# A change to a kernel

A Trainium2 kernel in raw Bass. Each change is traced through the code before it is run; then its result is given, and at the end why.

## The inputs

From the reference program:

~~~python
kernel_name = 'mk_flamingo_gated_d2_seqx_r8_1ddd31'
~~~

The reference program's inputs, by name, type and shape:

~~~text
x: float32 [8, 256, 256]
ctx_2048: float32 [8, 64, 256]
mask_1xSxS2_ff0: float32 [1, 256, 64]
g_xattn: float32 [2]
g_ffn: float32 [2]
L0_xattn_Wq: float32 [256, 2048]
L0_xattn_bq: float32 [2048]
L0_xattn_Wk: float32 [256, 512]
L0_xattn_bk: float32 [512]
L0_xattn_Wv: float32 [256, 512]
L0_xattn_bv: float32 [512]
L0_xattn_Wo: float32 [2048, 256]
L0_xattn_qn_w: float32 [128]
L0_xattn_kn_w: float32 [128]
L0_ffn_wq: float32 [256, 2048]
L0_ffn_bq: float32 [2048]
L0_ffn_wk: float32 [256, 2048]
L0_ffn_bk: float32 [2048]
L0_ffn_wv: float32 [256, 2048]
L0_ffn_bv: float32 [2048]
L0_ffn_wo: float32 [2048, 256]
L0_ffn_bo: float32 [256]
L0_ffn_ln1_w: float32 [256]
L0_ffn_ln1_b: float32 [256]
L0_ffn_ln2_w: float32 [256]
L0_ffn_ln2_b: float32 [256]
L0_ffn_w_gate: float32 [256, 4]
L0_ffn_we1: float32 [4, 256, 256]
L0_ffn_be1: float32 [4, 256]
L0_ffn_we2: float32 [4, 256, 256]
L0_ffn_be2: float32 [4, 256]
L1_xattn_wq: float32 [256, 2048]
L1_xattn_wk: float32 [256, 512]
L1_xattn_wv: float32 [256, 512]
L1_xattn_wo: float32 [2048, 256]
L1_xattn_wk_ctx: float32 [256, 512]
L1_xattn_wv_ctx: float32 [256, 512]
L1_xattn_q_norm_w: float32 [128]
L1_xattn_k_norm_w: float32 [128]
L1_ffn_gate_w: float32 [704, 256]
L1_ffn_up_w: float32 [704, 256]
L1_ffn_down_w: float32 [256, 704]
L1_ffn_gate_s: float32 [704]
L1_ffn_up_s: float32 [704]
L1_ffn_down_s: float32 [256]
~~~

## The kernel

This version passes the check below. Parts that the changes do not touch are left out, as marked.

~~~python
from collections import namedtuple
from contextlib import ExitStack
import numpy as np
import concourse.bass as bass
from concourse import mybir
F32 = mybir.dt.float32
F32R = mybir.dt.float32r
ALU = mybir.AluOpType
ACT = mybir.ActivationFunctionType
AX = mybir.AxisListType
P = 128
B, S, D = 8, 256, 256
SC = 64
T = S // P
KD = D // P
HD = 128
NH, NKV = 16, 4
G = 4
HG = NH // G
GW = HG * HD
E = 4
NI = G * B
FM = 6
FW = FM * P
# ... lines 25 to 30 stand in the diff
RowNorm = namedtuple("RowNorm", "stats inverse rows turn")
def ds(i, n=1):
    return bass.ds(i, n)
def pos(n):
    return max(n, 0) if isinstance(n, int) else n
# ... lines 36 to 42 left out
def build(nc, d, out, spill, stop=99):
    ctx = ExitStack()
    with ctx:
# ... lines 46 to 55 left out
        def sb(name, shape, dt=F32, where=ctx):
            return where.enter_context(nc.sbuf_tensor(name, shape, dt))
        pA = psum("pA", [P, 2, 512])
        pT = psum("pT", [P, 2, 512])
        pS = psum("pS", [P, 2, 512])
        pO = psum("pO", [P, 512])
        pF = psum("pF", [P, 512])
        R = sb("R", [P, B * T, D])
        XTh = sb("XTh", [P, KD, B * S], F32R)
        XTl = sb("XTl", [P, KD, B * S], F32R)
        Wh = [sb(f"Wh{k}", [P, n], F32R) for k, n in enumerate((8 * CW_F0, WSLOT))]
        Wl = [sb(f"Wl{k}", [P, n], F32R) for k, n in enumerate((8 * CW_F0, WSLOT))]
# ... lines 68 to 93 left out
        def split(pool, raw_in, split_hi, split_done, cw, step, s, slot):
# ... lines 95 to 100 left out
            pool.tensor_tensor(Wl[slot][:, ds(col, cw)], raw, hi.bitcast(F32),
                               ALU.subtract).then_inc(split_done, 1)
# ... lines 103 to 116 left out
        before = sb("before", [P, E, E])
        def row_norm(name, scope, xn=None, first=0, keep=0):
# ... lines 119 to 195 left out
        def first_high(e, b, xa):
            e.activation(XTh[:, :, columns(b)], xa, ACT.Copy).then_inc(n1["hi"], 1)
# ... lines 198 to 205 left out
        def low_w(pool, split_hi, split_done, cw, step, s, slot):
            at = ds((step % 8) * cw, cw)
            pool.wait_ge(split_hi, step + 1)
            pool.tensor_tensor(Wl[slot][:, at], RAW[:, s, 0:cw], Wh[slot][:, at].bitcast(F32),
                               ALU.subtract).then_inc(split_done, 1)
        def three(e, o, ah, al, bh, bl, first, last):
            e.matmul(o, ah, bh, start=first, stop=False)
            e.matmul(o, ah, bl, start=False, stop=False)
            return e.matmul(o, al, bh, start=False, stop=last)
# ... lines 215 to 217 left out
        def folded(e, q, step, s):
# ... lines 219 to 221 left out
            e.tensor_tensor(RAW[:, s, 0:n], RAW[:, s, 0:n], q0[:, s, 0:n], ALU.subtract).then_inc(q["fold"], 1)
# ... lines 223 to 226 left out
        def folded_high(e, q, step, s, slot):
# ... lines 228 to 232 left out
            e.activation(Wh[slot][:, ds(c * CW_X0, CW_X0)], RAW[:, s, 0:CW_X0], ACT.Copy).then_inc(q["hi"], 1)
# ... lines 234 to 244 left out
        def first_stage(name, q, norm, xn, cT, wkv, kb, ss, KTh, KTl, VT, Ah, Al, bk, bv, wcol, mask):
# ... lines 246 to 280 left out
            def pe(e):
# ... lines 282 to 299 left out
                def weights_of(h):
# ... lines 301 to 303 left out
                    key_weights(e, 0, h, KTh, KTl, pT[:, h % 2, :]).then_inc(q["ap"], 1)
                def norm_tr(b):
                    e.wait_ge(q["one"], 1)
# ... lines 307 to 329 left out
            def act(e):
                def squares(c):
# ... lines 332 to 345 left out
                def take_keys(c):
                    e.wait_ge(q["t"], c + 1)
                    e.activation(KTh[:, :, c * P:(c + 1) * P], pT[:, c % 2, :].rearrange("p (h n) -> p h n", h=NKV),
                                 ACT.Copy, scale=wcol[:, 2:3]).then_inc(q["te"], 1)
                def weights_high(h):
                    e.wait_ge(q["ap"], h + 1)
                    e.activation(of_head(Ah, h), by_batch(pT[:, h % 2, :]), ACT.Copy).then_inc(q["ah"], 1)
                def high(b):
                    e.wait_ge(q["tr"], b + 1)
                    e.activation(XTh[:, :, columns(b)], halves_of(bank(b)), ACT.Copy).then_inc(q["nhi"], 1)
# ... lines 356 to 387 left out
            def dve(e):
# ... lines 389 to 398 left out
                def low(b):
                    e.wait_ge(q["nhi"], b + 1)
                    e.tensor_tensor(XTl[:, :, columns(b)], halves_of(bank(b)), XTh[:, :, columns(b)].bitcast(F32),
                                    ALU.subtract).then_inc(q["nlo"], 1)
                def keys_low(c):
                    e.wait_ge(q["te"], c + 1)
# ... lines 405 to 408 left out
                def weights_low(h):
                    e.wait_ge(q["ah"], h + 1)
                    e.tensor_tensor(of_head(Al, h), by_batch(pT[:, h % 2, :]), of_head(Ah, h).bitcast(F32),
                                    ALU.subtract).then_inc(q["al"], 1)
# ... lines 413 to 437 left out
            def pool(e):
                def inverse(c):
                    e.wait_ge(q["sq"], c + 1)
                    e.tensor_scalar(ss[:, c, :], ss[:, c, :], 1.0 / HD, 1e-6, ALU.mult, ALU.add).then_inc(q["p"], 1)
# ... lines 442 to 449 left out
                e.memset(xn[:, :, :, 0:1], 1.0).then_inc(q["one"], 1)
# ... lines 451 to 513 left out
        def cross_attention_0():
# ... lines 515 to 545 left out
            PT = sb("x0_PT", [P, 2, 2, S], F32, x0)
            VSh = sb("x0_VSh", [P, P], F32R, x0)
            VSl = sb("x0_VSl", [P, P], F32R, x0)
# ... lines 549 to 579 left out
            def pool(e):
                def vs(i):
# ... lines 582 to 586 left out
                    e.tensor_tensor(VSl[:, :], src, VSh[:, :].bitcast(F32), ALU.subtract).then_inc(q["vs"], 1)
# ... lines 588 to 720 left out
            def act(e):
# ... lines 722 to 726 left out
                def squares(i, s, t):
# ... lines 728 to 849 left out
        def self_attention(name, scope, w_here, cw_here, w_next, cw_next):
            NQ, NT = 6, 4
            SW, OFF, WID, MASK = 3 * P, (0, P), (P, S), (slice(P, S), slice(0, S))
# ... lines 853 to 857 left out
            qT = sb(name + "_qT", [P, 2, HG, S], F32, scope)
            kT = sb(name + "_kT", [P, 2, HG, S], F32, scope)
            V = sb(name + "_V", [P, 2, T, GW], F32, scope)
# ... lines 861 to 864 left out
            PT = sb(name + "_PT", [P, 2, SW], F32, scope)
            OTh = sb(name + "_OTh", [P, 2, HG, S], F32R, scope)
            OTl = sb(name + "_OTl", [P, 2, HG, S], F32R, scope)
# ... lines 868 to 878 left out
            turns = []
# ... lines 880 to 884 left out
            place = {x: c for c, x in enumerate(turns)}
            def at_p(i, h):
                return place["p", i, h]
# ... lines 888 to 901 left out
            def pe(e):
# ... lines 903 to 924 left out
                def p_tr(i, h):
                    c = at_p(i, h)
                    e.wait_ge(q["pn"], HG * i + h + 1)
                    e.wait_ge(q["te"], pos(c - 1))
# ... lines 929 to 932 left out
                def attend(i, h):
                    e.wait_ge(q["te"], at_p(i, h) + 1)
                    e.wait_ge(q["ot"], HG * i + h)
                    if h == 0:
                        e.wait_ge(q["taken"], NQ * i + NQ)
                    v = slice(h * HD, (h + 1) * HD)
                    e.matmul(pO[:, 0:S], V[:, i % 2, 0, v], PT[:, h % 2, 0:S], start=True, stop=False)
                    e.matmul(pO[:, P:S], V[:, i % 2, 1, v], PT[:, h % 2, S:S + P], start=False, stop=True
                             ).then_inc(q["pv"], 1)
                def out_proj(i, t):
                    g = i // 8
                    e.wait_ge(q["ot"], HG * i + HG)
# ... lines 945 to 953 left out
                def first_tr(b):
                    c = place["first", b]
                    e.wait_ge(q["te"], c - 1)
                    first_turn(e, b, xn1, pT[:, c % 2, :]).then_inc(q["tr"], 1)
                def norm_tr(b):
                    c = place["norm", b]
                    e.wait_ge(q["te"], c - 1)
                    norm.turn(e, b, pT[:, c % 2, :]).then_inc(q["tr"], 1)
                def logits(b):
                    c = place["gate", b]
                    e.wait_ge(q["te"], c)
# ... lines 965 to 982 left out
                for i in range(NI):
                    j, k = i + 1, i + 2
                    one, two = j < NI, k < NI
# ... lines 986 to 1034 left out
            def act(e):
# ... lines 1036 to 1050 left out
                def p_ev(i, h):
                    c = at_p(i, h)
                    e.wait_ge(q["tr"], c + 1)
                    e.wait_ge(q["pv"], pos(HG * i + h - 1))
                    e.activation(PT[:, h % 2, :], pT[:, c % 2, 0:SW], ACT.Copy).then_inc(q["te"], 1)
                def exp(i, h):
                    e.wait_ge(q["sct"], HG * i + h + 1)
                    for t in range(T):
                        x = PB[:, h, OFF[t]:OFF[t] + WID[t]]
                        ins = e.activation(x, x, ACT.Exp, scale=-1.0, bias=nm[:, h, t:t + 1],
                                           accum_out=sm[:, h, t:t + 1])
# ... lines 1062 to 1068 left out
                def o_ev(i, h):
                    e.wait_ge(q["pv"], HG * i + h + 1)
                    e.wait_ge(q["f"], pos(i - 1))
                    e.activation(OTh[:, i % 2, h, :], pO[:, 0:S], ACT.Copy).then_inc(q["oth"], 1)
                def first_ev(b):
# ... lines 1074 to 1076 left out
                    first_affine(e, xa1, pT[:, c % 2, :]).then_inc(q["te"], 1)
# ... lines 1078 to 1085 left out
                def norm_ev(b):
# ... lines 1087 to 1092 left out
                    ins.then_inc(q["te"], 1)
                def norm_high(b):
                    e.wait_ge(q["te"], place["norm", b] + 1)
                    e.activation(XTh[:, :, columns(b)], xa[:, b % 2], ACT.Copy).then_inc(q["nhi"], 1)
                def logits_ev(b):
                    c = place["gate", b]
                    e.wait_ge(q["tr"], c + 1)
                    e.activation(lgs[:, T * b:T * b + T, :], pT[:, c % 2, 0:T * E].rearrange("p (t e) -> p t e", t=T),
                                 ACT.Copy).then_inc(q["te"], 1)
# ... lines 1102 to 1111 left out
                for i in range(NI):
                    j, k = i + 1, i + 2
                    one, two = j < NI, k < NI
# ... lines 1115 to 1128 left out
                    if 1 <= i <= 4:
                        e.wait_ge(q["te"], place["first", i + 3] + 1)
# ... lines 1131 to 1161 left out
            def dve(e):
                e.wait_ge(q["const"], 96)
                def take(i, n):
# ... lines 1165 to 1173 left out
                    else:
# ... lines 1175 to 1177 left out
                        e.wait_ge(q["pv"], pos(HG * (i - 1)))
                        e.tensor_tensor(V[:, i % 2, n - 4, :], pA[:, n % 2, :], bv[:, g % 2, :], ALU.add
                                        ).then_inc(q["taken"], 1)
                def soft(i, h):
                    e.wait_ge(q["sc"], HG * i + h + 1)
                    if i:
                        e.wait_ge(q["tr"], at_p(i - 1, h) + 1)
# ... lines 1185 to 1194 left out
                def o_low(i, h):
                    e.wait_ge(q["oth"], HG * i + h + 1)
                    e.tensor_tensor(OTl[:, i % 2, h, :], pO[:, 0:S], OTh[:, i % 2, h, :].bitcast(F32),
                                    ALU.subtract).then_inc(q["ot"], 1)
# ... lines 1199 to 1223 left out
                def norm_rows(b):
                    if b >= 2:
                        e.wait_ge(q["tr"], place["norm", b - 2] + 1)
# ... lines 1227 to 1229 left out
                def norm_low(b):
                    e.wait_ge(q["nhi"], b + 1)
                    e.tensor_tensor(XTl[:, :, columns(b)], xa[:, b % 2], XTh[:, :, columns(b)].bitcast(F32),
                                    ALU.subtract).then_inc(q["nlo"], 1)
# ... lines 1234 to 1242 left out
                for i in range(NI):
                    j, k = i + 1, i + 2
                    one, two = j < NI, k < NI
# ... lines 1246 to 1259 left out
                    if i < 4:
                        if i:
                            e.wait_ge(q["tr"], place["first", i + 3] + 1)
# ... lines 1263 to 1269 left out
                    o_low(i, 2)
                    if i:
                        add_out(i - 1)
                    if one:
# ... lines 1274 to 1285 left out
                    if one:
# ... lines 1287 to 1289 left out
                    o_low(i, 3)
# ... lines 1291 to 1299 left out
            def pool(e):
                e.wait_ge(q["const"], 96)
                def rotate(i, n):
                    m, g = NT * i + n, i // 8
                    y = sw[:, n, :, :]
                    x = (kT if n % 2 else qT)[:, i % 2, 2 * (n // 2):2 * (n // 2) + 2, :]
# ... lines 1306 to 1325 left out
        def feed_up(e, i, m):
            c = FM * i + m
            e.wait_ge(ff_up["h"], pos(c - 1))
            for j, at in ((0, 0), (1, KD * FW)):
                o = pA[:, m % 2, j * S:(j + 1) * S]
                for k in range(KD):
                    w = slice(at + k * FW + m * P, at + k * FW + (m + 1) * P)
                    xh, xl = XTh[:, k, i * S:(i + 1) * S], XTl[:, k, i * S:(i + 1) * S]
                    e.matmul(o, Wh[1][:, w], xh, start=(k == 0), stop=False)
# ... lines 1335 to 1341 stand in the diff
            NU, NT = 3, 3
            WKV = KD * GW
            t2 = sb("x1_t2", [P, T, GW], F32, scope)
# ... lines 1345 to 1360 stand in the diff
                j = [i + 1] * (i + 1 < NI)
                turns += [("p", i, 0), ("p", i, 1)] + [("q", x, n) for x in j for n in (0, 1)] + [("p", i, 2)]
                turns += [("q", x, 2) for x in j] + [("norm", i - 26)] * (i >= 26) + [("p", i, 3)]
            place = {x: c for c, x in enumerate(turns)}
            def at_qk(i, n):
# ... lines 1366 to 1371 stand in the diff
            def halves(x, swap=False):
                v = x.rearrange("p (a d) -> p a d", a=2)
                return v[:, ::-1, :] if swap else v
            def table(x, t):
                return bc(halves(x[:, t, :]), 1, HG)
            def proj_kv(e, i):
# ... lines 1378 to 1381 left out
                for t in range(T):
                    for k in range(KD):
                        cc = slice(WKV + k * 2 * HD, WKV + (k + 1) * 2 * HD)
                        ins = three(e, pA[:, NU * i % 2, t * 2 * HD:(t + 1) * 2 * HD], x_part(XTh, i, k, t),
                                    x_part(XTl, i, k, t), Wh[(g + 1) % 2][:, cc], Wl[(g + 1) % 2][:, cc],
                                    k == 0, k == KD - 1)
                ins.then_inc(q["proj"], 1)
            def proj_q(e, i, t):
# ... lines 1390 to 1394 left out
                else:
                    e.wait_ge(q["tk"], i + 1)
                for k in range(KD):
                    cc = slice(k * GW, (k + 1) * GW)
                    ins = three(e, pA[:, (NU * i + 1 + t) % 2, :], x_part(XTh, i, k, t), x_part(XTl, i, k, t),
                                Wh[(g + 1) % 2][:, cc], Wl[(g + 1) % 2][:, cc], k == 0, k == KD - 1)
# ... lines 1401 to 1407 stand in the diff
                                      ident[:, :])
# ... lines 1409 to 1426 stand in the diff
                for h in range(HG):
                    x = pA[:, (NU * i + 1 + t) % 2, h * HD:(h + 1) * HD]
                    ins = e.activation(x, x, ACT.Square, accum_out=ssq[:, t, h:h + 1])
                ins.then_inc(q["tq"], 1)
            def q_ev(e, i, t):
                c = at_qk(i, t)
                e.wait_ge(q["tr"], c + 1)
                e.wait_ge(q["sc"], HG * i)
                e.activation(qT[:, :, t * P:(t + 1) * P], pT[:, c % 2, :].rearrange("p (h n) -> p h n", h=HG),
                             ACT.Copy).then_inc(q["te"], 1)
            def k_ev(e, i):
                c = at_qk(i, 2)
                e.wait_ge(q["tr"], c + 1)
                e.wait_ge(q["sc"], pos(HG * (i - 1)))
                e.activation(kT[:, i % 2, SC:SC + S], pT[:, c % 2, 0:S], ACT.Copy).then_inc(q["te"], 1)
            def take_q(e, i, t):
# ... lines 1443 to 1447 left out
                if i:
                    e.wait_ge(q["tr"], at_qk(i - 1, t) + 1)
                e.tensor_tensor(heads(QR[:, t, :]), heads(b), table(cosT, t), ALU.mult).then_inc(q["rot"], 1)
            def rotate_k(e, i):
                e.wait_ge(q["rk"], i + 1)
                if i >= 2:
                    e.wait_ge(q["tr"], at_qk(i - 2, 2) + 1)
                x = pA[:, NU * i % 2, :].rearrange("p (t a n) -> p t a n", t=T, a=2)
                for t in range(T):
# ... lines 1457 to 1464 stand in the diff
                e.wait_ge(q["sc"], pos(HG * (i - 1)))
                e.tensor_copy(kT[:, i % 2, :].rearrange("p (a n) -> p a n", n=SC)[:, ::5, :],
                              bc(KT[:, g, b * SC:(b + 1) * SC], 1, 2))
            def inverse_norm_k(e, i):
                e.wait_ge(q["kv"], i + 1)
                e.tensor_scalar(ssk[:, :], ssk[:, :], 1.0 / HD, 1e-6, ALU.mult, ALU.add).then_inc(q["rka"], 1)
                e.wait_ge(q["rka"], i + 1)
                e.tensor_tensor(ssk[:, :], ssk[:, :], mhalf[:, 0:T], ALU.pow).then_inc(q["rk"], 1)
            def sum_k(e, i):
                e.wait_ge(q["tk"], i + 1)
                e.tensor_tensor(KR[:, i % 2, :, :], KR[:, i % 2, :, :], tk[:, i % 2, :, :], ALU.add
                                ).then_inc(q["rope"], 1)
            def sum_q(e, i, t):
                e.wait_ge(q["rot"], T * i + t + 1)
                e.tensor_tensor(QR[:, t, :], QR[:, t, :], t2[:, t, :], ALU.add).then_inc(q["rope"], 1)
            def inverse_norms_q(e, i):
                e.wait_ge(q["tq"], T * i + T)
                e.wait_ge(q["sct"], pos(HG * (i - 1)))
                a = nrq[:, i % 2].rearrange("p t h -> p (t h)")
                e.tensor_scalar(a, ssq[:, :, :].rearrange("p t h -> p (t h)"), HD * 1e-6, None, ALU.add
                                ).then_inc(q["rqa"], 1)
                e.wait_ge(q["rqa"], i + 1)
# ... lines 1487 to 1511 stand in the diff
            def sp(e):
                for i in range(NI):
# ... lines 1514 to 1521 left out
            def pe(e):
                def scores(i, h):
                    e.wait_ge(q["te"], at_qk(i, 2) + 1)
                    e.wait_ge(q["sct"], pos(HG * i + h - 1))
                    e.matmul(pS[:, h % 2, 0:SC + P], qT[:, h, 0:P], kT[:, i % 2, SC + P:2 * SC + S],
                             start=True, stop=True)
                    e.matmul(pS[:, h % 2, SC + P:2 * SC + P + S], qT[:, h, P:S], kT[:, i % 2, 0:SC + S],
                             start=True, stop=True).then_inc(q["sc"], 1)
# ... lines 1530 to 1567 stand in the diff
                    e.wait_ge(q["tk"], NI)
                    e.wait_ge(q["split"], NI - 2)
                    e.wait_ge(q["nlo"], 1)
                    feed_up(e, 0, m)
                scores(0, 0)
                proj_q(e, 1, 0)
                scores(0, 1)
                proj_q(e, 1, 1)
                for i in range(NI):
                    j, k = i + 1, i + 2
                    one, two = j < NI, k < NI
                    p_tr(i, 0)
                    scores(i, 2)
                    if two:
# ... lines 1582 to 1588 stand in the diff
                        q_tr(e, j, 0)
# ... lines 1590 to 1596 stand in the diff
                    else:
# ... lines 1598 to 1604 stand in the diff
                        proj_q(e, k, 0)
                    if i >= 26:
                        norm_tr(i - 26)
                    p_tr(i, 3)
                    if one:
# ... lines 1610 to 1616 stand in the diff
            def act(e):
# ... lines 1618 to 1625 stand in the diff
                        x = PB[:, h, OFF[t]:OFF[t] + WID[t]]
                        ins = e.activation(x, x, ACT.Exp, scale=-1.0, bias=nm[:, h, t:t + 1],
                                           accum_out=sm[:, h, t:t + 1])
                    ins.then_inc(q["ex"], 1)
                def normalise(i, h):
                    e.wait_ge(q["rs"], HG * i + h + 1)
                    for t in range(T):
# ... lines 1633 to 1642 stand in the diff
                    e.wait_ge(q["f"], pos(i - 1))
                    high_w(e, raw_in, q["hi"], cw_next if g == G - 1 else cw_here, i, i % 2, g % 2)
                def norm_ev(b):
                    c = place["norm", b]
                    e.wait_ge(q["tr"], c + 1)
                    e.wait_ge(q["nlo"], b)
                    e.activation(xa, pT[:, c % 2, :].rearrange("p (k n) -> p k n", k=KD), ACT.Copy
                                 ).then_inc(q["te"], 1)
                    e.wait_ge(q["te"], c + 1)
                    e.activation(XTh[:, :, columns(b)], xa, ACT.Copy).then_inc(q["nhi"], 1)
                exp(0, 0)
                squares(e, 1, 0)
                normalise(0, 0)
                exp(0, 1)
                squares(e, 1, 1)
                for i in range(NI):
                    j, k = i + 1, i + 2
                    one, two = j < NI, k < NI
                    p_ev(i, 0)
                    normalise(i, 1)
# ... lines 1663 to 1681 stand in the diff
                    if i >= 26:
                        norm_ev(i - 26)
                    p_ev(i, 3)
                    if one:
                        normalise(j, 0)
                    if two:
# ... lines 1688 to 1694 stand in the diff
                e.activation(unused[:, :], mhalf[:, 0:1], ACT.Silu)
                phase_end(e, name)
            def dve(e):
                def soft(i, h):
# ... lines 1699 to 1701 left out
                    if i:
                        e.wait_ge(q["tr"], at_p(i - 1, h) + 1)
                    for t in range(T):
                        x = slice(OFF[t], OFF[t] + WID[t])
                        ins = e.tensor_tensor_reduce(PB[:, h, x], pS[:, h % 2, x], mask[:, x],
                                                     nrq[:, i % 2, t, h:h + 1], 1e38, ALU.add, ALU.min,
                                                     nm[:, h, t:t + 1])
                    ins.then_inc(q["sct"], 1)
                def recip(i, h):
# ... lines 1711 to 1720 stand in the diff
                    r = R[:, T * (i % 8):T * (i % 8) + T, :]
                    e.scalar_tensor_tensor(r, pF[:, :].rearrange("p (t n) -> p t n", t=T), tanhg[:, 2:3], r,
                                           ALU.mult, ALU.add).then_inc(q["acc"], 1)
                def norm_rows(b):
                    if b >= 2:
                        e.wait_ge(q["tr"], place["norm", b - 2] + 1)
# ... lines 1727 to 1730 left out
                take_q(e, 1, 0)
                recip(0, 0)
                soft(0, 1)
                take_q(e, 1, 1)
                recip(0, 1)
                for i in range(NI):
                    j, k = i + 1, i + 2
# ... lines 1738 to 1766 stand in the diff
                add_out(NI - 1)
                phase_end(e, name)
            def pool(e):
                e.memset(half[:, :], 0.0).then_inc(q["vz"], 1)
                for t in range(T):
                    e.wait_ge(q["vz"], t + 1)
                    e.memset(half[t * SC:(t + 1) * SC, t:t + 1], 1.0).then_inc(q["vz"], 1)
# ... lines 1774 to 1784 stand in the diff
                def norm_low(b):
                    e.wait_ge(q["nhi"], b + 1)
                    e.tensor_tensor(XTl[:, :, columns(b)], xa, XTh[:, :, columns(b)].bitcast(F32),
                                    ALU.subtract).then_inc(q["nlo"], 1)
# ... lines 1789 to 1818 left out
        def experts(scope, head, KT, VC, kn, tables, mask):
            name = "moe"
            NM = D // P
            NB = B * T
            NU = B * E
            W2 = E * KD * D
            xsp = sb("moe_xs", [P, 2, T, D], F32, scope)
# ... lines 1826 to 1830 left out
            xn = sb("n3_xn", [P, 2, T, D], F32, scope)
# ... lines 1832 to 1841 left out
            b2 = sb("moe_b2", [P, E * D], F32, scope)
            cT = head.t2
            wk, wv = head.QR, head.qT[:, :, :].rearrange("p (k a) n -> p k (a n)", k=KD)
            kb = VC[:, 0:4, :]
            ss = sb("c1_ss", [P, 4, NKV], F32, scope)
            wrow = head.KR[:, :, :, :].rearrange("p u t n -> p (u t) n")
            unused = sb("moe_unused", [P, 1], F32, scope)
            cosT, sinT, cosk, sink = tables
# ... lines 1850 to 1876 left out
            def pe(e):
# ... lines 1878 to 1909 left out
                def norm_tr(b):
                    e.wait_ge(q["nlo"], b)
                    norm.turn(e, b, pF[:, :]).then_inc(q["ntr"], 1)
# ... lines 1913 to 1939 left out
            def act(e):
                def context_squares(x):
# ... lines 1942 to 1944 left out
                    for h in range(NKV):
                        ins = e.activation(wrow[:, h, :], kb[:, x, h * HD:(h + 1) * HD], ACT.Square,
                                           accum_out=ss[:, x, h:h + 1])
                    ins.then_inc(q["csq"], 1)
                def context_t_ev(x):
                    e.wait_ge(q["ct"], x + 1)
                    e.activation(KT[:, :, x * P:(x + 1) * P], pO[:, :].rearrange("p (h n) -> p h n", h=NKV),
                                 ACT.Copy, scale=kn[:, 0:1]).then_inc(q["cte"], 1)
# ... lines 1953 to 1959 left out
                def norm_high(b):
                    e.wait_ge(q["ntr"], b + 1)
                    e.activation(XTh[:, :, columns(b)], by_half(pF[:, :]), ACT.Copy).then_inc(q["nhi"], 1)
# ... lines 1963 to 1999 left out
            def dve(e):
# ... lines 2001 to 2036 left out
                def low(c):
                    e.wait_ge(q["hhi"], c + 1)
                    e.tensor_tensor(HMl[:, c % 4], bank(c).rearrange("p (m n) -> p m n", m=NM),
                                    HMh[:, c % 4].bitcast(F32), ALU.subtract).then_inc(q["hlo"], 1)
# ... lines 2041 to 2074 left out
                def norm_low(b):
                    e.wait_ge(q["nhi"], b + 1)
                    e.tensor_tensor(XTl[:, :, columns(b)], by_half(pF[:, :]), XTh[:, :, columns(b)].bitcast(F32),
                                    ALU.subtract).then_inc(q["nlo"], 1)
                def context_copy(x):
                    e.wait_ge(q["ck"], x + 1)
                    e.tensor_copy(kb[:, x, :], pO[:, :]).then_inc(q["ckb"], 1)
                def context_norm(x):
                    e.wait_ge(q["crk"], x + 1)
                    v = kb[:, x, :].rearrange("p (h d) -> p h d", h=NKV)
                    e.tensor_tensor(v, v, bc(ss[:, x, :], 2, HD), ALU.mult).then_inc(q["ckn"], 1)
# ... lines 2086 to 2116 left out
            def pool(e):
                def context_inverse(x):
                    e.wait_ge(q["csq"], x + 1)
                    e.tensor_scalar(ss[:, x, :], ss[:, x, :], 1.0 / HD, 1e-6, ALU.mult, ALU.add).then_inc(q["cp"], 1)
# ... lines 2121 to 2163 left out
        def feed_forward(scope):
# ... lines 2165 to 2183 left out
            def pe(e):
                def norm_tr(b):
                    norm.turn(e, b, pT[:, b % 2, :]).then_inc(q["tr"], 1)
# ... lines 2187 to 2224 left out
            def dve(e):
# ... lines 2226 to 2229 left out
                def low(b):
                    e.wait_ge(q["nhi"], b - 5)
                    e.tensor_tensor(XTl[:, :, columns(b)], pT[:, b % 2, :].rearrange("p (k n) -> p k n", k=KD),
                                    XTh[:, :, columns(b)].bitcast(F32), ALU.subtract).then_inc(q["nlo"], 1)
# ... lines 2234 to 2259 left out
            def pool(e):
# ... lines 2261 to 2264 left out
                def body(i, s, _):
                    for m in range(FM):
# ... lines 2267 to 2271 left out
                        e.tensor_tensor(HDl[:, s, m, :], HDf[:, m % 2, :], HDh[:, s, m, :].bitcast(F32),
                                        ALU.subtract).then_inc(q["hl"], 1)
# ... lines 2274 to 2443 left out
~~~

## The check

Each version is built for the chip and then run in the instruction-level simulator with its race detector on. The run must end, and the outputs must be finite and agree with the reference within bounds. A version can fail by a data race, a semaphore race, a deadlock, NaN or inf, wrong values, a read of memory that it has not written, or a refusal by the build. The simulator fills memory that was never written with NaN and refuses most reads of bytes that still belong to an earlier tile.

## Change 1, to the kernel above

~~~diff
--- before.py
+++ after.py
@@ -25,6 +25,7 @@
 WSLOT = 2 * KD * FW + FM * D
 CW_X0, CW_F0, CW_MOE, CW_X1, CW_FF = 384, 512, 512, 320, WSLOT // 8
 HB = B // 2
+PR = HG // 2
 NEG = -1e30
 H2 = HD // 2
 Phase = namedtuple("Phase", "sync gpsimd scalar vector tensor")
@@ -1335,7 +1336,7 @@
                     e.matmul(o, Wh[1][:, w], xl, start=False, stop=False)
                     ins = e.matmul(o, Wl[1][:, w], xh, start=False, stop=(k == KD - 1))
             ins.then_inc(ff_up["gu"], 1)
-        Head = namedtuple("Head", "q QR qT kT V KR nrq at_p at_qk place proj_kv proj_q q_tr k_tr take_kv squares q_ev k_ev "
+        Head = namedtuple("Head", "q QR qT kT Vh Vl KR nrq at_p at_qk bank_free place proj_kv proj_q q_tr k_tr take_kv squares q_ev k_ev "
                           "take_q rotate_k context_keys inverse_norm_k sum_k sum_q inverse_norms_q t2")
         def cross_head(scope, KT, tables):
             cosT, sinT, cosk, sink = tables
@@ -1345,16 +1346,16 @@
             QR = sb("x1_QR", [P, T, GW], F32, scope)
             KR = sb("x1_KR", [P, 2, T, HD], F32, scope)
             tk = sb("x1_tk", [P, 2, T, HD], F32, scope)
-            sk = sb("x1_sk", [P, T, HD], F32, scope)
             ssq = sb("x1_ssq", [P, T, HG], F32, scope)
             nrq = sb("x1_nrq", [P, 2, T, HG], F32, scope)
             ssk = sb("x1_ssk", [P, T], F32, scope)
             qT = sb("x1_qT", [P, HG, S], F32, scope)
             kT = sb("x1_kT", [P, 2, 2 * SC + S], F32, scope)
-            V = sb("x1_V", [P, 3, T, HD], F32, scope)
+            Vh = sb("x1_Vh", [P, 3, T, HD], F32R, scope)
+            Vl = sb("x1_Vl", [P, 3, T, HD], F32R, scope)
             names = ("nhi", "nlo", "raw0", "raw1", "hi", "split", "proj", "kv", "tk", "tq", "rot", "rka", "rk", "rope", "rqa",
                      "rqb", "rq", "tr", "te", "sc", "sct", "ex", "rs", "pn", "pv", "oth", "ot", "f", "acc",
-                     "vz", "vs")
+                     "vz", "vs", "vsf", "vsh", "pl")
             q = {x: lasting_sem("x1_" + x) for x in names}
             turns = [("q", 0, 0), ("q", 0, 1), ("q", 0, 2)]
             for i in range(NI):
@@ -1366,6 +1367,10 @@
                 return place["q", i, n]
             def at_p(i, h):
                 return place["p", i, h]
+            def bank_free(e, c):
+                e.wait_ge(q["te"], pos(c - 1))
+                if c >= 2 and turns[c - 2][0] == "p":
+                    e.wait_ge(q["pl"], HG * turns[c - 2][1] + turns[c - 2][2] + 1)
             def heads(x, swap=False):
                 v = x.rearrange("p (h a d) -> p h a d", a=2, d=H2)
                 return v[:, :, ::-1, :] if swap else v
@@ -1401,7 +1406,7 @@
                 ins.then_inc(q["proj"], 1)
             def q_tr(e, i, t):
                 c = at_qk(i, t)
-                e.wait_ge(q["te"], pos(c - 1))
+                bank_free(e, c)
                 e.wait_ge(q["rope"], NT * i + 2 + t)
                 for h in range(HG):
                     ins = e.transpose(pT[:, c % 2, h * P:(h + 1) * P], QR[:, t, h * HD:(h + 1) * HD],
@@ -1409,18 +1414,18 @@
                 ins.then_inc(q["tr"], 1)
             def k_tr(e, i):
                 c = at_qk(i, 2)
-                e.wait_ge(q["te"], pos(c - 1))
+                bank_free(e, c)
                 e.wait_ge(q["rope"], NT * i + 1)
                 for t in range(T):
                     ins = e.transpose(pT[:, c % 2, (1 - t) * P:(2 - t) * P], KR[:, i % 2, t, :], ident[:, :])
                 ins.then_inc(q["tr"], 1)
             def take_kv(e, i):
                 e.wait_ge(q["proj"], NU * i + 1)
-                e.wait_ge(q["pv"], pos(HG * (i - 2)))
+                e.wait_ge(q["pv"], pos(PR * (i - 2)))
                 x = pA[:, NU * i % 2, :].rearrange("p (t a n) -> p t a n", t=T, a=2)
                 for t in range(T):
-                    e.activation(sk[:, t, :], x[:, t, 0, :], ACT.Square, accum_out=ssk[:, t:t + 1])
-                e.activation(V[:, i % 3, :, :], x[:, :, 1, :], ACT.Copy).then_inc(q["kv"], 1)
+                    e.activation(tk[:, i % 2, t, :], x[:, t, 0, :], ACT.Square, accum_out=ssk[:, t:t + 1])
+                e.activation(Vh[:, i % 3, :, :], x[:, :, 1, :], ACT.Copy).then_inc(q["kv"], 1)
             def squares(e, i, t):
                 e.wait_ge(q["rot"], T * i + t + 1)
                 e.wait_ge(q["rqa"], i)
@@ -1457,8 +1462,9 @@
                     r = ssk[:, t:t + 1]
                     e.scalar_tensor_tensor(halves(KR[:, i % 2, t, :]), halves(x[:, t, 0, :]), r,
                                            halves(cosk[:, t, :]), ALU.mult, ALU.mult)
-                    ins = e.scalar_tensor_tensor(halves(tk[:, i % 2, t, :]), halves(x[:, t, 0, :], True), r,
-                                                 halves(sink[:, t, :]), ALU.mult, ALU.mult)
+                    e.scalar_tensor_tensor(halves(tk[:, i % 2, t, :]), halves(x[:, t, 0, :], True), r,
+                                           halves(sink[:, t, :]), ALU.mult, ALU.mult)
+                ins = e.tensor_tensor(Vl[:, i % 3, :, :], x[:, :, 1, :], Vh[:, i % 3, :, :].bitcast(F32), ALU.subtract)
                 ins.then_inc(q["tk"], 1)
             def context_keys(e, i):
                 g, b = i // 8, i % 8
@@ -1487,25 +1493,28 @@
                 e.tensor_tensor(a, a, mhalf[:, :], ALU.pow).then_inc(q["rqb"], 1)
                 e.wait_ge(q["rqb"], i + 1)
                 e.tensor_scalar(a, a, -1.0, None, ALU.mult).then_inc(q["rq"], 1)
-            return Head(q, QR, qT, kT, V, KR, nrq, at_p, at_qk, place, proj_kv, proj_q, q_tr, k_tr, take_kv, squares, q_ev,
+            return Head(q, QR, qT, kT, Vh, Vl, KR, nrq, at_p, at_qk, bank_free, place, proj_kv, proj_q, q_tr, k_tr, take_kv, squares, q_ev,
                         k_ev, take_q, rotate_k, context_keys, inverse_norm_k, sum_k, sum_q, inverse_norms_q, t2)
         def cross_attention_1(scope, head, KT, VC, mask, w_here, cw_here, w_next, cw_next):
             name = "x1"
-            (q, QR, qT, kT, V, KR, nrq, at_p, at_qk, place, proj_kv, proj_q, q_tr, k_tr, take_kv, squares, q_ev, k_ev, take_q,
+            (q, QR, qT, kT, Vh, Vl, KR, nrq, at_p, at_qk, bank_free, place, proj_kv, proj_q, q_tr, k_tr, take_kv, squares, q_ev, k_ev, take_q,
              rotate_k, context_keys, inverse_norm_k, sum_k, sum_q, inverse_norms_q, t2) = head
             NU, NT = 3, 3
+            AT = 8 * CW_X1
             OFF, WID = (0, SC + P), (SC + P, SC + S)
             WO = KD * (GW + 2 * HD)
-            VS = sb(name + "_VS", [P, 2, T, HD], F32, scope)
+            VS = sb(name + "_VS", [P, T, HD], F32, scope)
+            PTh, PTl = (x[0][:, AT:AT + 2 * 4 * P].rearrange("p (a n) -> p a n", a=2) for x in (Wh, Wl))
+            VSh, VSl = (x[0][:, AT + 8 * P:AT + 8 * P + 2 * T * HD].rearrange("p (s t n) -> p s t n", s=2, t=T)
+                        for x in (Wh, Wl))
             half = sb(name + "_half", [P, T], F32, scope)
             unused = sb(name + "_unused", [P, 1], F32, scope)
             PB = sb(name + "_P", [P, HG, 4 * P], F32, scope)
             nm = sb(name + "_nm", [P, HG, T], F32, scope)
             sm = sb(name + "_sm", [P, HG, T], F32, scope)
             rs = sb(name + "_rs", [P, HG, T], F32, scope)
-            PT = sb(name + "_PT", [P, 2, 4 * P], F32, scope)
-            OTh = sb(name + "_OTh", [P, 2, HG, S], F32R, scope)
-            OTl = sb(name + "_OTl", [P, 2, HG, S], F32R, scope)
+            OTh = sb(name + "_OTh", [P, 3, 2, S], F32R, scope)
+            OTl = sb(name + "_OTl", [P, 3, 2, S], F32R, scope)
             xa = KT[:, 2, :].rearrange("p (k n) -> p k n", k=KD)
             norm = row_norm("n4", scope, KT[:, 0:2, :].rearrange("p u (t n) -> p u t n", t=T))
             raw_in = [q["raw0"], q["raw1"]]
@@ -1530,38 +1539,43 @@
                 def p_tr(i, h):
                     c = at_p(i, h)
                     e.wait_ge(q["pn"], HG * i + h + 1)
-                    e.wait_ge(q["te"], pos(c - 1))
+                    bank_free(e, c)
                     for j, b in enumerate((1, 0, 3, 2)):
                         ins = e.transpose(pT[:, c % 2, j * P:(j + 1) * P], PB[:, h, b * P:(b + 1) * P],
                                           ident[:, :])
                     ins.then_inc(q["tr"], 1)
-                def attend(i, h):
-                    e.wait_ge(q["te"], at_p(i, h) + 1)
-                    e.wait_ge(q["ot"], HG * i + h)
-                    if h == 0:
-                        e.wait_ge(q["kv"], i + 1)
+                def attend(i, hp):
+                    m = PR * i + hp
+                    e.wait_ge(q["pl"], HG * i + 2 * hp + 2)
+                    e.wait_ge(q["ot"], m)
+                    if hp == 0:
+                        e.wait_ge(q["tk"], i + 1)
                         e.wait_ge(q["vs"], i + 1)
-                    e.matmul(pO[:, 0:S], V[:, i % 3, 0, :], PT[:, h % 2, P:P + S], start=True, stop=False)
-                    e.matmul(pO[:, P:S], V[:, i % 3, 1, :], PT[:, h % 2, P + S:2 * P + S], start=False, stop=False)
+                    o = pO[:, :].rearrange("p (a n) -> p a n", a=2)
+                    s, v = i % 2, i % 3
+                    three(e, o, Vh[:, v, 0, :], Vl[:, v, 0, :], PTh[:, :, P:P + S], PTl[:, :, P:P + S], True, False)
+                    three(e, o[:, :, P:S], Vh[:, v, 1, :], Vl[:, v, 1, :], PTh[:, :, P + S:2 * P + S],
+                          PTl[:, :, P + S:2 * P + S], False, False)
                     for t in range(T):
-                        ins = e.matmul(pO[:, t * P:(t + 1) * P], VS[:, i % 2, t, :], PT[:, h % 2, 0:P],
-                                       start=False, stop=(t == 1))
+                        ins = three(e, o[:, :, t * P:(t + 1) * P], VSh[:, s, t, :], VSl[:, s, t, :], PTh[:, :, 0:P],
+                                    PTl[:, :, 0:P], False, t == 1)
                     ins.then_inc(q["pv"], 1)
                 def out_proj(i, t):
                     g = i // 8
-                    e.wait_ge(q["ot"], HG * i + HG)
+                    e.wait_ge(q["ot"], PR * i + PR)
                     e.wait_ge(q["split"], 8 * g)
                     e.wait_ge(q["acc"], i)
                     r = slice(t * P, (t + 1) * P)
                     for h in range(HG):
                         cc = slice(WO + h * D, WO + (h + 1) * D)
-                        ins = three(e, pF[:, t * D:(t + 1) * D], OTh[:, i % 2, h, r], OTl[:, i % 2, h, r],
+                        m = (PR * i + h // 2) % 3
+                        ins = three(e, pF[:, t * D:(t + 1) * D], OTh[:, m, h % 2, r], OTl[:, m, h % 2, r],
                                     Wh[(g + 1) % 2][:, cc], Wl[(g + 1) % 2][:, cc], h == 0, h == HG - 1)
                     if t == T - 1:
                         ins.then_inc(q["f"], 1)
                 def norm_tr(b):
                     c = place["norm", b]
-                    e.wait_ge(q["te"], c - 1)
+                    bank_free(e, c)
                     norm.turn(e, b, pT[:, c % 2, :]).then_inc(q["tr"], 1)
                 def next_up(e, m):
                     e.wait_ge(q["tq"], T * NI)
@@ -1582,7 +1596,6 @@
                         proj_kv(e, k)
                     if not one:
                         next_up(e, 0)
-                    attend(i, 0)
                     p_tr(i, 1)
                     scores(i, 3)
                     if one:
@@ -1590,7 +1603,7 @@
                         q_tr(e, j, 1)
                     if i:
                         out_proj(i - 1, 0)
-                    attend(i, 1)
+                    attend(i, 0)
                     p_tr(i, 2)
                     if one:
                         k_tr(e, j)
@@ -1598,7 +1611,6 @@
                         next_up(e, 1)
                     if i:
                         out_proj(i - 1, 1)
-                    attend(i, 2)
                     if one:
                         scores(j, 0)
                     if two:
@@ -1610,7 +1622,7 @@
                         scores(j, 1)
                     if two:
                         proj_q(e, k, 1)
-                    attend(i, 3)
+                    attend(i, 1)
                 out_proj(NI - 1, 0)
                 out_proj(NI - 1, 1)
                 phase_end(e, name)
@@ -1618,8 +1630,8 @@
                 def p_ev(i, h):
                     c = at_p(i, h)
                     e.wait_ge(q["tr"], c + 1)
-                    e.wait_ge(q["pv"], pos(HG * i + h - 1))
-                    e.activation(PT[:, h % 2, :], pT[:, c % 2, :], ACT.Copy).then_inc(q["te"], 1)
+                    e.wait_ge(q["pv"], PR * i + h // 2)
+                    e.activation(PTh[:, h % 2, :], pT[:, c % 2, :], ACT.Copy).then_inc(q["te"], 1)
                 def exp(i, h):
                     e.wait_ge(q["sct"], HG * i + h + 1)
                     for t in range(T):
@@ -1633,10 +1645,12 @@
                         x = PB[:, h, OFF[t]:OFF[t] + WID[t]]
                         ins = e.activation(x, x, ACT.Copy, scale=rs[:, h, t:t + 1])
                     ins.then_inc(q["pn"], 1)
-                def o_ev(i, h):
-                    e.wait_ge(q["pv"], HG * i + h + 1)
-                    e.wait_ge(q["f"], pos(i - 1))
-                    e.activation(OTh[:, i % 2, h, :], pO[:, 0:S], ACT.Copy).then_inc(q["oth"], 1)
+                def o_ev(i, hp):
+                    m = PR * i + hp
+                    e.wait_ge(q["pv"], m + 1)
+                    e.wait_ge(q["f"], pos(i - 1 + hp))
+                    e.activation(OTh[:, m % 3], pO[:, :].rearrange("p (a n) -> p a n", a=2), ACT.Copy
+                                 ).then_inc(q["oth"], 1)
                 def w_high(i):
                     g = i // 8
                     e.wait_ge(q["proj"], NU * 8 * g)
@@ -1663,19 +1677,17 @@
                     exp(i, 2)
                     if two:
                         take_kv(e, k)
-                    o_ev(i, 0)
                     p_ev(i, 1)
                     normalise(i, 2)
                     if one:
                         q_ev(e, j, 0)
                         q_ev(e, j, 1)
                     exp(i, 3)
-                    o_ev(i, 1)
+                    o_ev(i, 0)
                     p_ev(i, 2)
                     if one:
                         k_ev(e, j)
                     normalise(i, 3)
-                    o_ev(i, 2)
                     w_high(i)
                     if one:
                         exp(j, 0)
@@ -1688,7 +1700,7 @@
                         squares(e, k, 0)
                     if one:
                         exp(j, 1)
-                    o_ev(i, 3)
+                    o_ev(i, 1)
                     if two:
                         squares(e, k, 1)
                 e.wait_ge(ff_up["scales"], 32)
@@ -1711,10 +1723,16 @@
                     e.wait_ge(q["ex"], HG * i + h + 1)
                     e.wait_ge(q["pn"], pos(HG * (i - 1) + h + 1))
                     e.reciprocal(rs[:, h, :], sm[:, h, :]).then_inc(q["rs"], 1)
-                def o_low(i, h):
-                    e.wait_ge(q["oth"], HG * i + h + 1)
-                    e.tensor_tensor(OTl[:, i % 2, h, :], pO[:, 0:S], OTh[:, i % 2, h, :].bitcast(F32),
-                                    ALU.subtract).then_inc(q["ot"], 1)
+                def p_low(i, h):
+                    c = at_p(i, h)
+                    e.wait_ge(q["te"], c + 1)
+                    e.tensor_tensor(PTl[:, h % 2, :], pT[:, c % 2, :], PTh[:, h % 2, :].bitcast(F32), ALU.subtract
+                                    ).then_inc(q["pl"], 1)
+                def o_low(i, hp):
+                    m = PR * i + hp
+                    e.wait_ge(q["oth"], m + 1)
+                    e.tensor_tensor(OTl[:, m % 3], pO[:, :].rearrange("p (a n) -> p a n", a=2),
+                                    OTh[:, m % 3].bitcast(F32), ALU.subtract).then_inc(q["ot"], 1)
                 def add_out(i):
                     e.wait_ge(q["f"], i + 1)
                     e.wait_ge(q["acc"], i)
@@ -1738,29 +1756,32 @@
                     one, two = j < NI, k < NI
                     soft(i, 2)
                     recip(i, 2)
-                    o_low(i, 0)
+                    p_low(i, 0)
+                    p_low(i, 1)
                     soft(i, 3)
                     if two:
                         rotate_k(e, k)
                     recip(i, 3)
                     if i >= 26:
                         norm_rows(i - 26)
-                    o_low(i, 1)
+                    o_low(i, 0)
+                    p_low(i, 2)
                     if i:
                         add_out(i - 1)
-                    o_low(i, 2)
                     if one:
                         soft(j, 0)
                     if two:
                         take_q(e, k, 0)
                     if one:
                         recip(j, 0)
+                    p_low(i, 3)
+                    if one:
                         soft(j, 1)
                     if two:
                         take_q(e, k, 1)
                     if one:
                         recip(j, 1)
-                    o_low(i, 3)
+                    o_low(i, 1)
                     if 25 <= i < NI - 1:
                         e.wait_ge(q["acc"], i)
                         norm.stats(e, i - 25)
@@ -1774,11 +1795,17 @@
                 e.wait_ge(q["vz"], T + 1)
                 def context_values(i):
                     g = i // 8
-                    e.wait_ge(q["pv"], pos(HG * (i - 1)))
+                    e.wait_ge(q["pv"], pos(PR * (i - 1)))
+                    e.wait_ge(q["vs"], i)
                     for t in range(T):
-                        ins = e.tensor_scalar(VS[:, i % 2, t, :], VC[:, i % 8, g * HD:(g + 1) * HD],
+                        ins = e.tensor_scalar(VS[:, t, :], VC[:, i % 8, g * HD:(g + 1) * HD],
                                               half[:, t:t + 1], None, ALU.mult)
-                    ins.then_inc(q["vs"], 1)
+                    ins.then_inc(q["vsf"], 1)
+                    e.wait_ge(q["vsf"], i + 1)
+                    e.tensor_copy(VSh[:, i % 2], VS[:, :, :]).then_inc(q["vsh"], 1)
+                    e.wait_ge(q["vsh"], i + 1)
+                    e.tensor_tensor(VSl[:, i % 2], VS[:, :, :], VSh[:, i % 2].bitcast(F32), ALU.subtract
+                                    ).then_inc(q["vs"], 1)
                 def w_low(i):
                     g = i // 8
                     low_w(e, q["hi"], q["split"], cw_next if g == G - 1 else cw_here, i, i % 2, g % 2)
~~~

### Trace

1. Hunks in order.
- `PR = HG // 2` = 2.
- `Head` gains `Vh Vl bank_free` and drops `V`.
- `sk` is gone. `V` becomes F32R `Vh`, `Vl`. New semaphores are `vsf`, `vsh`, `pl`.
- `bank_free` replaces the `te` wait in `q_tr`, `k_tr`, `p_tr`, `norm_tr` (PSUM `pT`).
- `take_kv` squares into `tk`, copies into `Vh`, and waits in `PR` units.
- `rotate_k` gains the `Vl` subtract, which now carries `tk`.
- `VS` is single. `PTh`, `PTl`, `VSh`, `VSl` are views of `Wh[0]`, `Wl[0]`. `OTh`, `OTl` have three slots of head pairs.
- `attend`, `o_ev`, `o_low` work by pair over all of `pO`. `out_proj` indexes by pair.
- `p_ev` writes `PTh`; `p_low` is new on Vector.
- The PE, ACT and DVE loops are reordered.
- `context_values` gains a split.

2. Names. `return Head(...)` lists `Vh, Vl, KR, nrq, at_p, at_qk, bank_free, place`, and the field string and the unpacking in `cross_attention_1` have the same order. The printed part of `experts` uses `head.t2`, `QR`, `qT`, `KR`, never `V`. This matches.

3. Do the weight views collide with weights? `AT` = 8*320 = 2560. `WO` = 2*(512+256) = 1536, plus 4*256 = 2560, so x1 weights end at 2560. `PTh` takes 2560:3584 and `VSh` 3584:4096; slot 0 has 8*512 = 4096 columns. `high_w(..., i % 2, g % 2)` writes slot 0 for g = 0 and 2 with `cw_here` = 320, ending at 2560. The wide `cw_next` comes at g = 3, in slot 1, and `feed_up` reads `Wh[1]`. `w_high(0)` already writes slot 0 with no reader to wait for, which fits a free slot at phase entry. The inside of `phase_end` is left out.

4. Space. During the head scope: -1 KiB `sk`, -3 `V`, +6 `Vh`/`Vl`, net +2 KiB while `experts` lives. In the x1 scope `PT` loses 4 KiB, `VS` 1, `OTh`/`OTl` 4 together, so x1 shrinks by 7 KiB net. The total in `experts` cannot be formed, nor can the semaphore count.

5. Squares into `tk[:, i % 2]`: may `sum_k(i-2)` on Pool still be reading it? `take_kv(i)` waits `proj` >= 3i+1. PE issues `proj_kv(k)` in trip k-2, after `k_tr(k-2)` of trip k-3, which waited `rope` >= 3(k-2)+1, the increment of `sum_k(k-2)`. For k = 2, `k_tr(0)` belongs to the head work. `rotate_k` overwrites the squares after `rk`, which follows `kv`, incremented by the last ACT instruction. The ACT queue is strict FIFO by the Trainium skill's PSUM page. That order holds.

6. `Vh[i % 3]`: the previous tenant is i-3, whose last attend gives `pv` = 2(i-3)+2 = 2(i-2), exactly the wait. `Vl` is written after `rk`, hence after `kv` and that `pv`. Readers wait `tk` >= i+1, now raised by the `Vl` subtract. The `pA` bank is reused by `proj_q(i, 1)` after the same `tk`, so the new DVE read is covered.

7. `pT` banks. Steady turns from c0: p0, p1, q0, q1, p2, q2, p3. `bank_free` asks te >= c-1 plus `pl` where c-2 is a p: q0 needs p_low(i,0), q1 needs p_low(i,1), p3 needs p_low(i,2), next p1 needs p_low(i,3). Trips 26 to 30 have norm before p3: norm needs p2. Trip 31: p0, p1, p2, norm, p3; p2 needs p0, norm needs p1, p3 needs p2. `pl` counts in order h = 0..3, so 4i+h+1 is exact. `p_low` itself waits `te` >= c+1, so ACT and DVE do not read the bank together.

8. `PTh[:, h % 2]`: `p_ev(i,0)` and (i,1) wait `pv` >= 2i; (i,2) and (i,3) wait 2i+1, the attend that read the old pair. That attend waited `pl` >= 4i+2, so the old `p_low` read is finished too. `PTl` inherits it through `te`.

9. Does the new order lock? Trip i.
- PE: p_tr0, scores2, proj_kv, p_tr1, scores3, q_tr0, q_tr1, out_proj(i-1,0), attend0, p_tr2, k_tr, out_proj(i-1,1), scores(j,0), proj_q, p_tr3, scores(j,1), proj_q, attend1.
- DVE: `p_low(i,1)` needs p_ev1, which follows `take_kv(k)`, fed by proj_kv ahead of p_tr1; neither needs soft3. q_tr1 then has its `pl`.
- `o_low(i,0)` needs attend0, whose `pl` >= 4i+2 and `ot` >= 2i are already there; out_proj(i-1,0) needs `ot` >= 2i, the end of the previous DVE trip.
- `p_low(i,2)` needs p_ev2, and that needs attend0.
- `add_out(i-1)` needs out_proj(i-1,1), which waits for nothing later on DVE.
- p_tr3 needs normalise3, fed by recip3, and p_low2; p_low3 sits before soft(j,1), while scores(j,1) follows p_tr3. Forward only.
- attend1 needs `pl` 4i+4 and `ot` 2i+1, both issued. At i = 31, `p_low(i,3)` is outside the `if one`. No cycle.

10. `OTh` slots: pair m overwrites m-3. For hp = 0 that is (i-2,1), released by f >= i-1; for hp = 1 it is (i-1,0), released by f >= i. The wait `pos(i - 1 + hp)` gives both. out_proj(i-1,1) precedes attend(i,1), so f = i arrives. `OTl` follows through `oth`.

11. Arithmetic. The first matmul, start=True, covers `pO` as 2 x 256 = 512 columns, one bank; later ones add, so `has_written` is set everywhere first. Columns `P:P+S`, `P+S:2P+S`, `0:P` match the old attend, per head. `out_proj` picks `(2i + h//2) % 3` and `h % 2`; for i = 1, h = 2 that is slot 0, where m = 3 was stored. Both operands of each matmul are F32R.

12. `context_values`: `VSh[i % 2]` was last read by attend(i-2,1), pv = 2(i-1), the wait used. The single `VS` is rewritten after `vs` >= i, raised by the reader of i-1. Copy and subtract each wait on the step before, which also meets the GPSIMD ordering warning. GPSIMD touches only SBUF. `vs` rises once per i, and attend waits i+1.

13. Every suspicion met its line. The riskiest new access is the second reader of `pT`, `p_low`, closed by the `pl` wait in `bank_free`. What stays open is 2 KiB more during `experts`, three semaphores and the hidden phase boundary. The forecast is a pass.

Verdict before the run: it passes the check (chance of passing: 84 in 100).

### Result

The version passed the check. It also gave the right result on a Trainium2 chip.

## Why change 1 passed

A near version deadlocked:

~~~text
DeadlockException: Deadlock detected!
simulate(): machine quiescent with 8 timeline(s) still parked — deadlock:
  Core 0: DVE waits for ACT, ACT waits for PE, PE waits for DVE.
  Core 0: DVE is stuck at I-13326 (EventSemaphore, just before kernel.py:1725): x1_ex (Sem248) is 3 and must be >= 4. ACT I-7147 (Activation, kernel.py:1639) would add 1, but comes 3 instructions after I-7143, where ACT is stuck; 124 more instructions would add to it.
[cut]
~~~

From that version to this one:

~~~diff
--- before.py
+++ after.py
@@ -1758,9 +1758,9 @@
                     recip(i, 2)
                     p_low(i, 0)
+                    p_low(i, 1)
                     soft(i, 3)
                     if two:
                         rotate_k(e, k)
                     recip(i, 3)
-                    p_low(i, 1)
                     if i >= 26:
                         norm_rows(i - 26)
~~~

The easiest place to break is Vector's order around the new `p_low`, because `bank_free` now makes PE wait on it. With `c = 6` for `q_tr(1, 1)`, `turns[4]` is `("p", 0, 1)`, so PE needs `pl` >= 2, the increment of `p_low(0, 1)`. The order rests on `p_low(i, 1)` standing before `recip(i, 3)`; its place relative to `soft(i, 3)` does not decide, since PE issues `scores(i, 3)` before `q_tr(e, j, 1)`. It needs only `p_ev(i, 1)`, which ACT issues before `q_ev(e, j, 1)`.

The near version put `p_low(i, 1)` after `recip(i, 3)`. Its message has DVE stuck with `x1_ex` at 3, needing 4. That is `recip(0, 3)`, since `HG * i + h + 1` = 4, waiting for `exp(0, 3)`. On ACT, `exp(i, 3)` comes after `q_ev(e, j, 1)`, which waits for `tr` of `q_tr(1, 1)`. That PE wait needs `p_low(0, 1)`, queued behind the stuck `recip(0, 3)`. This closes the printed cycle of DVE, ACT and PE. The printed part of the message names the semaphore of DVE's wait only; that ACT is stuck in `q_ev` and PE in `bank_free` is likely, read from the code. The deciding rule, an in-order queue per engine with no way past a blocked wait, comes from the skill pages; the counts come from the code.

The trace in hindsight. The forecast was right. Steps 7 and 9 decided it: "q1 needs p_low(i,1)", and "`p_low(i,1)` needs p_ev1" with "neither needs soft3". Step 9 did not follow the neighbouring edge from `recip(i, 3)` through `exp(i, 3)` and `q_ev(e, j, 1)` back to `q_tr`, which is what makes the position necessary. Steps 3, 4 and 13 left open the inside of `phase_end`, the `experts` space with 2 KiB more, and three further semaphores. The pass settles that the kernel builds within space and that the phase boundary showed no fault in the simulator; the chip run gave a right result.

To carry over. When a bank-reuse wait is extended to a new reader on another engine, follow every wait queued before that reader on its own engine, here `recip` through `exp` and `q_ev`, and check that none depends on the turn that the reader must release.
